# A change to a kernel

A Trainium2 kernel in Tile for eight cores. Each change is traced through the code before it is run; then its result is given, and at the end why.

## The inputs

From the reference program:

~~~python
kernel_name = 'mk_flamingo_gated_d1_seqx_r4_ab5aec'
~~~

The reference program's inputs, by name, type and shape, before any split over the cores:

~~~text
x: bfloat16 [4, 512, 512]
ctx_2048: bfloat16 [4, 1024, 512]
g_xattn: bfloat16 [1]
g_ffn: bfloat16 [1]
L0_xattn_wq: bfloat16 [512, 512]
L0_xattn_bq: bfloat16 [512]
L0_xattn_wkv: bfloat16 [1024, 512]
L0_xattn_bkv: bfloat16 [1024]
L0_xattn_wp: bfloat16 [512, 512]
L0_xattn_bp: bfloat16 [512]
L0_ffn_gate_w: bfloat16 [512, 1536]
L0_ffn_up_w: bfloat16 [512, 1536]
L0_ffn_down_w: bfloat16 [1536, 512]
L0_ffn_gate_scale: bfloat16 [1536]
L0_ffn_up_scale: bfloat16 [1536]
L0_ffn_down_scale: bfloat16 [512]
~~~

## The kernel

This version passes the check below.

~~~python
from contextlib import ExitStack
import concourse.bass as bass
from concourse import mybir
from concourse.libnrt import PhysicalAddress, get_dma_mask_from_physical
from concourse.masks import make_identity
from concourse.replica_groups import logical_to_physical_core_id
FP = mybir.dt.float32
BF = mybir.dt.bfloat16
U16 = mybir.dt.uint16
I32 = mybir.dt.int32
ACT = mybir.ActivationFunctionType
ALU = mybir.AluOpType
AX = mybir.AxisListType
PSUM = bass.MemoryType.PSUM
SUM_LO, SUM_HI = 1e-20, 1e25
MAGIC = 12582912.0
SCALE = 1.0 / (32.0 ** 0.5)
ALL8 = ("core_a", "core_b", "hbm")
BATCH = ("core_a", "core_b")
def input_shard_spec():
    return {
        "x": (BATCH, "hbm", None),
        "ctx_2048": (BATCH, "hbm", None),
        "L0_xattn_wq": ("hbm", None),
        "L0_xattn_bq": ("hbm",),
        "L0_xattn_wp": (ALL8, None),
        "L0_ffn_gate_w": (BATCH, "hbm"),
        "L0_ffn_up_w": (BATCH, "hbm"),
        "L0_ffn_down_w": (None, ALL8),
        "L0_ffn_gate_scale": ("hbm",),
        "L0_ffn_up_scale": ("hbm",),
        "L0_ffn_down_scale": (ALL8,),
    }
def _phys(arm, r):
    return logical_to_physical_core_id(arm.logical - arm.logical % 8 + r, arm.node_id_4)
def _target(arm, r):
    ph = _phys(arm, r)
    pa = PhysicalAddress.from_phys(ph, node_id=arm.node_id_4)
    return dict(
        pid=pa.pnc,
        routing_id=pa.rid,
        dma_engine_mask=get_dma_mask_from_physical(arm.pa.phys, ph),
    )
def _count(arm, src, dst):
    return bin(get_dma_mask_from_physical(_phys(arm, src), _phys(arm, dst))).count("1")
def kernel(tc, ins, outs):
    nc = tc.nc
    out = outs[0]
    V, S, G, T = nc.vector, nc.scalar, nc.gpsimd, nc.tensor
    POOL = mybir.EngineType.Pool
    with ExitStack() as st:
        sb = st.enter_context(tc.tile_pool(name="sb", bufs=1))
        wk = st.enter_context(tc.tile_pool(name="wk", bufs=2))
        pp = st.enter_context(tc.tile_pool(name="pp", bufs=4))
        ps = st.enter_context(tc.tile_pool(name="ps", bufs=1, space=PSUM))
        def s_tile():
            return ps.tile([128, 2, 512], FP, tag="s", bufs=2, name="s")
        def b_tile(dt=FP):
            return ps.tile([128, 512] if dt == FP else [128, 1024], dt, tag="b", bufs=3, name="b")
        ctx_sb = sb.tile([128, 4, 512], BF, name="ctx_sb")
        cv = ins["ctx_2048"].rearrange("a (t p) c -> p (a t) c", p=128)
        x_sb = sb.tile([128, 2, 512], BF, name="x_sb")
        xv = ins["x"].rearrange("a (t p) c -> p (a t) c", p=128)
        wq_sb = sb.tile([128, 2, 512], BF, name="wq_sb")
        wkv_sb = sb.tile([128, 4, 512], BF, name="wkv_sb", tag="wkv_sb")
        S.dma_start(out=ctx_sb[:, 0:2], in_=cv[:, 0:2])
        nc.sync.dma_start(out=x_sb[:, 0], in_=xv[:, 0])
        wqv = ins["L0_xattn_wq"].rearrange("(t p) c -> p t c", p=128)
        nc.sync.dma_start(out=wq_sb[:, 0], in_=wqv[:, 0])
        S.dma_start(out=ctx_sb[:, 2:4], in_=cv[:, 2:4])
        spid = nc.sync.partition_id()
        h256 = (spid % 2) * 256
        wkv = ins["L0_xattn_wkv"]
        bkv = ins["L0_xattn_bkv"]
        bk_sb = sb.tile([128, 2], BF, name="bk_sb")
        bq_sb = sb.tile([128, 2], BF, name="bq_sb")
        bv_b = sb.tile([128, 256], BF, name="bv_b")
        bp_b = sb.tile([128, 512], BF, name="bp_b")
        g_b = sb.tile([128, 2], BF, name="g_b")
        wp_sb = sb.tile([64, 512], BF, name="wp_sb")
        gud = sb.tile([128, 2304], BF, name="gud")
        sc_b = sb.tile([128, 1600], BF, name="sc_b")
        nc.sync.dma_start(out=wkv_sb[:, 0:2], in_=wkv[bass.ds(h256, 256), :].rearrange("(t p) c -> p t c", p=128))
        nc.sync.dma_start(out=bk_sb[:], in_=bkv[bass.ds(h256, 256)].rearrange("(t p) -> p t", p=128))
        nc.sync.dma_start(out=bq_sb[:], in_=ins["L0_xattn_bq"].rearrange("(t p) -> p t", p=128))
        nc.sync.dma_start(out=wq_sb[:, 1], in_=wqv[:, 1])
        nc.sync.dma_start(out=wkv_sb[:, 2:4], in_=wkv[bass.ds(h256 + 512, 256), :].rearrange("(t p) c -> p t c", p=128))
        nc.sync.dma_start(out=x_sb[:, 1], in_=xv[:, 1])
        nc.sync.dma_start(out=gud[:, 0:768], in_=ins["L0_ffn_gate_w"][:, :])
        nc.sync.dma_start(out=gud[:, 768:1536], in_=ins["L0_ffn_up_w"][:, :])
        nc.sync.dma_start(out=sc_b[:, 0:768], in_=ins["L0_ffn_gate_scale"][:].partition_broadcast(128))
        nc.sync.dma_start(out=sc_b[:, 768:1536], in_=ins["L0_ffn_up_scale"][:].partition_broadcast(128))
        nc.sync.dma_start(out=wp_sb[:], in_=ins["L0_xattn_wp"][:, :])
        nc.sync.dma_start(out=gud[:, 1536:2304].rearrange("p (c o) -> p c o", c=12),
                          in_=ins["L0_ffn_down_w"].rearrange("(c p) o -> p c o", p=128))
        nc.sync.dma_start(out=sc_b[:, 1536:1600], in_=ins["L0_ffn_down_scale"][:].partition_broadcast(128))
        nc.sync.dma_start(out=g_b[:, 1:2], in_=ins["g_ffn"][:].partition_broadcast(128))
        nc.sync.dma_start(out=g_b[:, 0:1], in_=ins["g_xattn"][:].partition_broadcast(128))
        nc.sync.dma_start(out=bv_b[:], in_=bkv[bass.ds(h256 + 512, 256)].partition_broadcast(128))
        nc.sync.dma_start(out=bp_b[:], in_=ins["L0_xattn_bp"][:].partition_broadcast(128))
        ms = tc.manual_schedule(engines={mybir.EngineType.PE, mybir.EngineType.Activation, mybir.EngineType.DVE, mybir.EngineType.Pool})
        ms.__enter__()
        junk = sb.tile([128, 512], BF, name="junk")
        V.memset(junk[:], 1.0)
        warm = sb.tile([128, 1], FP, name="warm")
        V.memset(warm[:], 0.0)
        S.activation(warm[:], warm[:], ACT.Tanh)
        ident = sb.tile([128, 128], BF, name="ident")
        make_identity(nc, ident[:])
        ones = sb.tile([128, 1], BF, name="ones")
        V.memset(ones[:], 1.0)
        magic = sb.tile([128, 1], FP, name="magic")
        V.memset(magic[:], MAGIC)
        onef = sb.tile([128, 1], FP, name="onef")
        V.memset(onef[:], 1.0)
        mhalf = sb.tile([128, 1], FP, name="mhalf")
        V.memset(mhalf[:], -0.5)
        tg = sb.tile([128, 2], FP, name="tg")
        bkf = sb.tile([128, 2], FP, name="bkf")
        bqf = sb.tile([128, 2], FP, name="bqf")
        ctxS = sb.tile([128, 4, 512], BF, name="ctxS")
        ctxR = sb.tile([128, 4, 512], BF, name="ctxR")
        xT = [sb.tile([128, 4, 128], BF, name=f"xT{t}") for t in range(2)]
        xR = [sb.tile([128, 4, 128], BF, name=f"xR{t}") for t in range(2)]
        payp = sb.tile([128, 4, 64], BF, name="payp")
        payg = sb.tile([128, 1536], BF, name="payg")
        payd = sb.tile([128, 12, 64], BF, name="payd")
        allp = sb.tile([128, 8, 256], BF, name="allp")
        allg = sb.tile([128, 8, 1536], BF, name="allg")
        alld = sb.tile([128, 8, 768], BF, name="alld")
        oS = [sb.tile([128, 256], BF, name=f"oS{t}") for t in range(2)]
        og = [sb.tile([128, 512], BF, name=f"og{t}") for t in range(2)]
        oR = [o[:, 256:512] for o in og]
        fin = [sb.tile([128, 512], BF, name=f"fin{t}") for t in range(2)]
        land0 = sb.tile([128, 8, 512], BF, name="land0")
        land1 = [sb.tile([128, 8, 256], BF, name=f"land1{t}") for t in range(2)]
        oS2 = [sb.tile([128, 256], BF, name=f"oS2{t}") for t in range(2)]
        og2 = [sb.tile([128, 512], BF, name=f"og2{t}") for t in range(2)]
        oR2 = [o[:, 256:512] for o in og2]
        fin2 = [sb.tile([128, 512], BF, name=f"fin2{t}") for t in range(2)]
        land2 = [sb.tile([128, 8, 512], BF, name=f"land2{t}") for t in range(2)]
        bad1 = sb.tile([1, 16], FP, name="bad1")
        bad8 = sb.tile([1, 8, 16], FP, name="bad8")
        cc = st.enter_context(tc.collective(
            replica_groups=[list(range(8))],
            shared_outs=[ctxR[:], xR[0][:], xR[1][:], allp[:], allg[:], alld[:], oR[0], oR[1],
                         land0[:], land1[0][:], land1[1][:],
                         bad8[:], oR2[0], oR2[1], land2[0][:], land2[1][:]],
            sems=16,
        ))
        s_c, s_x0, s_x1, s_wp, s_wg, s_wd, s_o0, s_o1, s_f0, s_f1, s_f2, s_bad, s_p0, s_p1, s_g0, s_g1 = cc.sems
        def pair_send(dst, src, sem):
            for arm in tc.SwitchCoreId([POOL]):
                me = arm.logical % 8
                cc.remote_dma(dst, src, remote_sem=sem, **_target(arm, me ^ 1))
                cc.wait_inc(sem, _count(arm, me ^ 1, me), acquire=[dst])
        def transpose4(dst, src_blocks, copier):
            n = src_blocks[0].shape[0]
            p = b_tile(BF)
            for k in range(4):
                T.transpose(p[:, k * n:(k + 1) * n], src_blocks[k], ident[:n, :n])
            copier(dst, p[:, 0:4 * n].rearrange("p (k n) -> p k n", k=4))
        def vcopy(o, i):
            V.tensor_copy(o, i)
        def acopy(o, i):
            S.activation(o, i, ACT.Copy)
        def ctx_tile(t):
            transpose4(ctxS[:, :, t * 128:(t + 1) * 128], [ctx_sb[:, t, k * 128:(k + 1) * 128] for k in range(4)], acopy)
        def ln_stats(src, tag):
            stt = wk.tile([128, 6], FP, name=f"st{tag}", tag="bnst")
            V.bn_stats(stt[:], src)
            return ln_rstd(stt[:], tag)
        def ln_rstd(stt, tag):
            mv = sb.tile([128, 2], FP, name=f"mv{tag}")
            V.bn_aggr(mv[:], stt)
            ve = sb.tile([128, 1], FP, name=f"ve{tag}")
            V.tensor_scalar(ve[:], mv[:, 1:2], 1e-5, None, op0=ALU.add)
            rstd = sb.tile([128, 1], FP, name=f"rstd{tag}")
            G.tensor_tensor(rstd[:], ve[:], mhalf[:], op=ALU.pow)
            return mv[:, 0:1], rstd
        def quant(dst, src, scl, sx, first=None, rest=None):
            rest = rest or V
            n, w = src.shape[0], src.shape[1]
            a = wk.tile([128, 512], FP, name="qa", tag="qa")
            if first is S:
                S.activation(a[:n, :w], src, ACT.Identity, bias=magic[:n], scale=scl)
            else:
                V.tensor_scalar(a[:n, :w], src, scl, MAGIC, op0=ALU.mult, op1=ALU.add)
            b = wk.tile([128, 512], FP, name="qb", tag="qb")
            rest.tensor_scalar(b[:n, :w], a[:n, :w], MAGIC + 127.0, MAGIC - 127.0, op0=ALU.min, op1=ALU.max)
            if sx is None:
                rest.tensor_scalar(dst, b[:n, :w], MAGIC, None, op0=ALU.subtract)
            else:
                rest.tensor_scalar(dst, b[:n, :w], MAGIC, sx, op0=ALU.subtract, op1=ALU.mult)
        xst = {}
        def x_stats(t):
            mean, rstd = ln_stats(x_sb[:, t], f"x{t}")
            xc = wk.tile([128, 512], FP, name="xc", tag="xc")
            V.tensor_scalar(xc[:], x_sb[:, t], mean, None, op0=ALU.subtract)
            am = sb.tile([128, 1], FP, name=f"am{t}")
            V.tensor_reduce(am[:], xc[:], axis=AX.X, op=ALU.max, apply_absolute_value=True)
            xst[t] = rstd, xc, am
        def x_quant(t):
            rstd, xc, am = xst[t]
            sx = sb.tile([128, 1], FP, name=f"sx{t}")
            V.tensor_scalar(sx[:], am[:], rstd[:], 1.0 / 127.0, op0=ALU.mult, op1=ALU.mult)
            V.tensor_scalar(sx[:], sx[:], 1e-8, None, op0=ALU.max)
            iv = sb.tile([128, 1], FP, name=f"iv{t}")
            V.reciprocal(iv[:], sx[:])
            V.tensor_scalar(iv[:], iv[:], rstd[:], None, op0=ALU.mult)
            xd = wk.tile([128, 512], BF, name="xd", tag="xd")
            quant(xd[:], xc[:], iv[:], sx[:])
            xst[t] = xd
        def x_out(t):
            transpose4(xT[t][:], [xst[t][:, k * 128:(k + 1) * 128] for k in range(4)], vcopy)
            pair_send(xR[t][:], xT[t][:], (s_x0, s_x1)[t])
        wqT = sb.tile([128, 4, 256], BF, name="wqT")
        wqs, wqi, wqd = [], [], []
        def wq_stats(j):
            am = sb.tile([128, 1], FP, name=f"wam{j}")
            V.tensor_reduce(am[:], wq_sb[:, j], axis=AX.X, op=ALU.max, apply_absolute_value=True)
            sw = sb.tile([128, 1], FP, name=f"wqs{j}")
            V.tensor_scalar(sw[:], am[:], 1.0 / 127.0, 1e-8, op0=ALU.mult, op1=ALU.max)
            iv = sb.tile([128, 1], FP, name=f"wiv{j}")
            V.reciprocal(iv[:], sw[:])
            wqs.append(sw)
            wqi.append(iv)
        def wq_quant(j, rest):
            wd = sb.tile([128, 512], BF, name=f"wd{j}")
            quant(wd[:], wq_sb[:, j], wqi[j][:], None, S if j == 0 else V, rest)
            wqd.append(wd)
        def wq_out(j):
            transpose4(wqT[:, :, j * 128:(j + 1) * 128], [wqd[j][:, k * 128:(k + 1) * 128] for k in range(4)], vcopy)
        wkvT = sb.tile([128, 4, 512], BF, name="wkvT")
        def wkv_tile(t, copier):
            transpose4(wkvT[:, :, t * 128:(t + 1) * 128], [wkv_sb[:, t, k * 128:(k + 1) * 128] for k in range(4)], copier)
        kT = [sb.tile([128, 1024], BF, name=f"kT{j}") for j in range(2)]
        qT = [sb.tile([128, 4, 128], BF, name=f"qT{j}") for j in range(2)]
        vS = sb.tile([128, 8, 8, 33], BF, name="vS")
        G.memset(vS[:, :, :, 32:33], 1.0)
        def ctx_rhs(half, k):
            return (ctxS, ctxR)[half][:, k, :]
        def k_proj(j, half, act):
            p = b_tile()
            for k in range(4):
                T.matmul(p[:], wkvT[:, k, j * 128:(j + 1) * 128], ctx_rhs(half, k), start=(k == 0), stop=(k == 3))
            o = kT[j][:, half * 512:(half + 1) * 512]
            if act:
                S.activation(o, p[:], ACT.Identity, bias=bkf[:, j:j + 1])
            else:
                V.tensor_scalar(o, p[:], bkf[:, j:j + 1], None, op0=ALU.add)
        def q_proj(j, slot):
            src = (xT[0], xR[0], xR[1], xT[1])[slot]
            p = b_tile()
            for k in range(4):
                T.matmul(p[:, 0:128], wqT[:, k, j * 128:(j + 1) * 128], src[:, k, :], start=(k == 0), stop=(k == 3))
            V.tensor_scalar(qT[j][:, slot, :], p[:, 0:128], wqs[j][:], bqf[:, j:j + 1], op0=ALU.mult, op1=ALU.add)
        def v_proj(kp, act):
            p = b_tile()
            for i in range(2):
                half, kk = kp // 2, (kp % 2) * 2 + i
                for k in range(4):
                    T.matmul(p[:, i * 256:(i + 1) * 256], ctx_rhs(half, k)[:, kk * 128:(kk + 1) * 128], wkvT[:, k, 256:512],
                             start=(k == 0), stop=(k == 3))
            o = vS[:, 2 * kp:2 * kp + 2, :, 0:32]
            i = p[:].rearrange("p (c h d) -> p c h d", c=2, h=8)
            if act:
                S.activation(o, i, ACT.Copy)
            else:
                V.tensor_copy(o, i)
        eb = sb.tile([128, 2304], U16, name="eb")
        em = eb[:].bitcast(BF)
        def prep_exp(lo, hi):
            V.tensor_scalar(eb[:, lo:hi], gud[:, lo:hi].bitcast(U16), 0x7F80, None, op0=ALU.bitwise_and)
            V.tensor_scalar(em[:, lo:hi], em[:, lo:hi], 2.0 ** -6, 1.5 * 2.0 ** 20, op0=ALU.max, op1=ALU.mult)
        def round_e4m3(E, lo, hi):
            t1 = wk.tile([128, 768], FP, name="t1", tag="t1")
            E.tensor_tensor(t1[:], gud[:, lo:hi], em[:, lo:hi], op=ALU.add)
            t2 = wk.tile([128, 768], FP, name="t2", tag="t2")
            E.tensor_tensor(t2[:], t1[:], em[:, lo:hi], op=ALU.subtract)
            return t2
        def bcast(dst, src, sem):
            inc = cc.remote_dma_broadcast_einops(dst[:], src, remote_sem=sem, repeat="R p f -> S p R f")
            cc.wait_inc(sem, inc, acquire=[dst[:]])
        def prep_half(E, lo):
            t2 = round_e4m3(E, lo, lo + 768)
            E.tensor_tensor(payg[:, lo:lo + 768], t2[:], sc_b[:, lo:lo + 768], op=ALU.mult)
        def prep_down():
            t2 = round_e4m3(G, 1536, 2304)
            ds2 = sb.tile([128, 64], FP, name="ds2")
            V.tensor_scalar(ds2[:], sc_b[:, 1536:1600], tg[:, 1:2], 0.5, op0=ALU.mult, op1=ALU.mult)
            G.tensor_tensor(payd[:], t2[:].rearrange("p (k i) -> p k i", k=12),
                            ds2[:].unsqueeze(1).broadcast_to([128, 12, 64]), op=ALU.mult)
        def wp_quant():
            am = sb.tile([64, 1], FP, name="wpam")
            V.tensor_reduce(am[:], wp_sb[:], axis=AX.X, op=ALU.max, apply_absolute_value=True)
            sw = sb.tile([64, 1], FP, name="wps")
            V.tensor_scalar(sw[:], am[:], 1.0 / 127.0, 1e-8, op0=ALU.mult, op1=ALU.max)
            iv = sb.tile([64, 1], FP, name="wpiv")
            V.reciprocal(iv[:], sw[:])
            wd = sb.tile([64, 512], BF, name="wpd", tag="wd0")
            quant(wd[:], wp_sb[:], iv[:], sw[:])
            xst["wp"] = wd
        def wp_out():
            transpose4(payp[:], [xst["wp"][:, k * 128:(k + 1) * 128] for k in range(4)], vcopy)
            bcast(allp, payp[:].rearrange("p k n -> p (k n)"), s_wp)
        def gate_w(k, c, base):
            o = base + (c % 6) * 128
            return allg[:, 2 * k + c // 6, o:o + 128]
        def down_w(c, r0, r1):
            return alld[:, r0:r1, c * 64:(c + 1) * 64]
        tiles = [(sl, hp, half) for sl in range(4) for half in range(2) for hp in range(4)]
        s_of, p_of, o_of = {}, {}, {}
        def qk(n):
            sl, hp, half = tiles[n]
            j, r0 = hp // 2, (hp % 2) * 64
            s = s_tile()
            for kk in range(4):
                for hh in range(2):
                    r = r0 + 32 * hh
                    T.matmul(s[:, hh, kk * 128:(kk + 1) * 128],
                             kT[j][r:r + 32, half * 512 + kk * 128: half * 512 + (kk + 1) * 128],
                             qT[j][r:r + 32, sl, :], start=True, stop=True, tile_position=(r, 0))
            s_of[n] = s
        def ex(n):
            p = pp.tile([128, 2, 512], BF, name="p", tag="p")
            S.activation(p[:], s_of.pop(n)[:], ACT.Exp, scale=SCALE)
            p_of[n] = p
        def o_tile():
            return ps.tile([128, 512], FP, tag="o", bufs=1, name="o")
        def o_view(t):
            return t[:, 0:264].rearrange("p (h d) -> p h d", h=8)
        def dummy(t, cols, start=False):
            w = 512 if start else 128
            for _ in range(cols // w):
                T.matmul(t[:, 512 - w:512], junk[:, 0:128], junk[:, 0:w], start=start, stop=True, skip_group_check=True)
        def scale_rows(dst, op, rc):
            t = wk.tile([128, 256], FP, name="on", tag="on")
            V.tensor_tensor(t[:].rearrange("p (h d) -> p h d", h=8), op[:, :, 0:32],
                            rc.unsqueeze(2).broadcast_to([128, 8, 32]), op=ALU.mult)
            V.tensor_tensor(dst, t[:], bv_b[:], op=ALU.add)
        def pv(n):
            sl, hp, half = tiles[n]
            if n % 8 == 0:
                o_of[sl] = o_tile()
            op, p = o_view(o_of[sl]), p_of.pop(n)
            for hh in range(2):
                for kk in range(4):
                    hd = hp * 2 + hh
                    T.matmul(op[:, hd, :], p[:, hh, kk * 128:(kk + 1) * 128], vS[:, half * 4 + kk, hd, :],
                             start=(n % 8 == 0 and hh == 0 and kk == 0), stop=(half == 1 and kk == 3), skip_group_check=True)
        sums = sb.tile([128, 4, 8], FP, name="sums")
        def bad_rows():
            ok = sb.tile([128, 32], FP, name="ok")
            fl = sums[:].rearrange("p s h -> p (s h)")
            V.tensor_scalar(ok[:], fl, SUM_LO, None, op0=ALU.is_ge)
            V.scalar_tensor_tensor(ok[:], fl, SUM_HI, ok[:], op0=ALU.is_le, op1=ALU.mult)
            okm = sb.tile([128, 1], FP, name="okm")
            V.tensor_reduce(okm[:], ok[:], axis=AX.X, op=ALU.min)
            bad = sb.tile([128, 1], BF, name="bad")
            V.tensor_scalar(bad[:], okm[:], -1.0, 1.0, op0=ALU.mult, op1=ALU.add)
            V.memset(bad1[:], 0.0)
            return bad
        def bad_send(bad):
            pc = o_tile()
            T.matmul(pc[0:1, 0:1], bad[:], ones[:], start=True, stop=True)
            V.tensor_copy(bad1[:, 0:1], pc[0:1, 0:1])
            inc = cc.remote_dma_broadcast_einops(bad8[:], bad1[:], remote_sem=s_bad, repeat="R p f -> S p R f")
            cc.wait_inc(s_bad, inc, acquire=[bad8[:]])
        def bad_sum():
            nbad = sb.tile([1, 1], I32, name="nbad")
            tot = sb.tile([1, 1], FP, name="tot")
            V.tensor_reduce(tot[:], bad8[:], axis=AX.XY, op=ALU.add)
            V.tensor_copy(nbad[:], tot[:])
            return nbad
        ocs = {}
        def norm_copy(sl):
            oc = ocs[sl] = wk.tile([128, 8, 33], FP, name="oc", tag="oc")
            V.tensor_copy(oc[:], o_view(o_of[sl]))
        def norm(sl, dst):
            oc = ocs[sl]
            rc = wk.tile([128, 8], FP, name="rc", tag="rc")
            V.reciprocal(rc[:], oc[:, :, 32])
            scale_rows(dst, oc, rc[:])
            V.tensor_copy(sums[:, sl, :], oc[:, :, 32])
        def norm_last(sl, dst):
            op = o_view(o_of[sl])
            rc = wk.tile([128, 8], FP, name="rc", tag="rc")
            V.reciprocal(rc[:], op[:, :, 32])
            scale_rows(dst, op, rc[:])
            S.activation(sums[:, sl, :], op[:, :, 32], ACT.Copy)
        wr = {}
        mode = {"late": False, "tail": False, "hold": False}
        def wp_rel():
            wpr = wr[0] = sb.tile([128, 4, 512], BF, name="wpr", tag="wkv_sb")
            hh = (wr["pid"] % 2) * 128
            src = allp
            for i in range(2):
                for e in range(2):
                    off = (hh + e * 64) if i == 0 else (128 - hh + e * 64)
                    G.tensor_copy(wpr[:, 2 * i + e, :].rearrange("p (r o) -> p r o", r=8), src[:, :, bass.ds(off, 64)])
        def block(t, og, dst, v=""):
            am2 = sb.tile([128, 2], FP, name=f"oam2{v or t}")
            for i in ((0, 1) if t == 0 else (1, 0)):
                V.tensor_reduce(am2[:, i:i + 1], og[:, i * 256:(i + 1) * 256], axis=AX.X, op=ALU.max, apply_absolute_value=True)
                yield 0
            so = sb.tile([128, 1], FP, name=f"so{v or t}")
            V.tensor_tensor(so[:], am2[:, 0:1], am2[:, 1:2], op=ALU.max)
            V.tensor_scalar(so[:], so[:], 1.0 / 127.0, 1e-8, op0=ALU.mult, op1=ALU.max)
            iv = sb.tile([128, 1], FP, name=f"oiv{v or t}")
            V.reciprocal(iv[:], so[:])
            yield 0
            oq = wk.tile([128, 512], BF, name="oq", tag="xd")
            quant(oq[:], og[:], iv[:], None)
            V.tensor_scalar(so[:], so[:], tg[:, 0:1], None, op0=ALU.mult)
            yield 0
            yield 0
            oT = sb.tile([128, 4, 128], BF, name=f"oT{v or t}", tag=f"oT{0 if v else t}")
            transpose4(oT[:], [oq[:, k * 128:(k + 1) * 128] for k in range(4)], vcopy)
            yield 512
            yield 0
            nh = 2 if t else 1
            cw = [slice(h * 512 // nh, (h + 1) * 512 // nh) for h in range(nh)]
            x1 = sb.tile([128, 512], FP, name=f"x1{v or t}", tag=f"x1{0 if v else t}")
            stt = wk.tile([128, 2, 6], FP, name=f"stx{v or t}", tag="bnst2")
            pr = [b_tile() for _ in cw]
            for h, cols in enumerate(cw):
                for k in range(4):
                    T.matmul(pr[h][:, cols], oT[:, k, :], wr[0][:, k, cols], start=(k == 0), stop=(k == 3))
            for h, cols in enumerate(cw):
                V.scalar_tensor_tensor(x1[:, cols], pr[h][:, cols], so[:], xb[t][:, cols], op0=ALU.mult, op1=ALU.add)
            yield 2048
            for h, cols in enumerate(cw):
                V.bn_stats(stt[:, h, :], x1[:, cols])
            mean, rstd = ln_rstd(stt[:, 0:nh, :], f"f{v or t}")
            yield 0
            xn = wk.tile([128, 512], BF, name="xn", tag="xd")
            V.tensor_scalar(xn[:], x1[:], mean, rstd[:], op0=ALU.subtract, op1=ALU.mult)
            yield 0
            xnT = sb.tile([128, 4, 128], BF, name=f"xnT{v or t}", tag=f"xnT{0 if v else t}")
            transpose4(xnT[:], [xn[:, k * 128:(k + 1) * 128] for k in range(4)], vcopy)
            yield 512
            yield 0
            fu = sb.tile([128, 12, 128], BF, name=f"fu{v or t}", tag=f"fu{0 if v else t}")
            for g in range(3):
                at = 3 if t == 0 and g == 0 else 1
                if mode["late"]:
                    s = ps.tile([128, 512], FP, tag="s", bufs=2, name="sg")
                    pw = (s[:], b_tile()[:])
                else:
                    pw = (b_tile()[:], b_tile()[:])
                for w, base in ((0, 0), (1, 768)):
                    for c4 in range(4):
                        for k in range(4):
                            T.matmul(pw[w][:, c4 * 128:(c4 + 1) * 128], gate_w(k, g * 4 + c4, base), xnT[:, k, :],
                                     start=(k == 0), stop=(k == 3))
                        if c4 == at and w == 1 and mode["late"] and t == 0:
                            th = pp.tile([128, 512], FP, name="th", tag="p")
                            S.activation(th[:], pw[0], ACT.Tanh, scale=0.5)
                            gs = pp.tile([128, 512], FP, name="gs", tag="p")
                            S.activation(gs[:], pw[0], ACT.Copy)
                            tt = wk.tile([128, 512], FP, name="tt", tag="t2")
                            S.activation(th[:], th[:], ACT.Identity, bias=onef[:])
                            G.tensor_tensor(tt[:], th[:], gs[:], op=ALU.mult)
                        elif c4 == at and w == 1:
                            th = wk.tile([128, 512], FP, name="th", tag="qa")
                            S.activation(th[:], pw[0], ACT.Tanh, scale=0.5)
                            tt = wk.tile([128, 512], FP, name="tt", tag="qb")
                            V.scalar_tensor_tensor(tt[:], th[:], 1.0, pw[0], op0=ALU.add, op1=ALU.mult)
                        if c4 == 3 and w == 1 and mode["late"] and t == 0:
                            us = wk.tile([128, 512], FP, name="us", tag="t1")
                            S.activation(us[:], pw[1], ACT.Copy)
                            G.tensor_tensor(fu[:, g * 4:(g + 1) * 4, :].rearrange("p c n -> p (c n)"), us[:], tt[:], op=ALU.mult)
                        elif c4 == 3 and w == 1:
                            V.tensor_tensor(fu[:, g * 4:(g + 1) * 4, :].rearrange("p c n -> p (c n)"), pw[1], tt[:], op=ALU.mult)
                        yield 512
            yield -1
            ph = [b_tile() for _ in range(nh)]
            for c0, c1 in (((0, 8), (8, 12)) if t else ((0, 12),)):
                for h in range(nh):
                    cols = slice(h * 512 // nh, (h + 1) * 512 // nh)
                    for c in range(c0, c1):
                        T.matmul(ph[h][:, cols], fu[:, c, :], down_w(c, h * 8 // nh, (h + 1) * 8 // nh), start=(c == 0), stop=(c == 11))
                        if c < 11:
                            yield 512 // nh
                    if c1 == 12:
                        V.tensor_tensor(dst[:, cols], ph[h][:, cols], x1[:, cols], op=ALU.add)
                        yield 1
        def final_send(land, src, sem):
            for arm in tc.SwitchCoreId([POOL]):
                me = arm.logical % 8
                cc.remote_dma(land[:, me, :], src, remote_sem=sem, **_target(arm, 0))
                if me == 0:
                    cc.wait_inc(sem, sum(_count(arm, r, 0) for r in range(8)), acquire=[land[:]])
        def store(land, t, cols):
            with tc.If(spid == 0):
                nc.sync.dma_start(out=out.rearrange("b n c -> (b n) c").rearrange("(r q p) c -> q p r c", r=8, q=2)[t][:, :, cols],
                                  in_=land[:])
        own0, own1 = og[0][:, 0:256], og[1][:, 0:256]
        xb = []
        def run(gens, budget):
            done = 0
            while gens and done < budget and not (mode["tail"] and mode["hold"]):
                c = next(gens[0], None)
                if c is None:
                    gens.pop(0)
                elif c == 0:
                    break
                elif c < 0:
                    mode["hold"] = mode["tail"]
                else:
                    done += c
            return done
        wt = o_tile()
        dummy(wt, 3072, True)
        ctx_tile(0)
        ctx_tile(1)
        x_stats(0)
        wq_stats(0)
        dummy(wt, 512, True)
        ctx_tile(2)
        ctx_tile(3)
        pair_send(ctxR[:], ctxS[:], s_c)
        x_quant(0)
        V.tensor_copy(bkf[:], bk_sb[:])
        V.tensor_copy(bqf[:], bq_sb[:])
        dummy(wt, 1024, True)
        wkv_tile(0, acopy)
        wq_quant(0, V)
        k_proj(0, 0, True)
        wkv_tile(1, acopy)
        x_out(0)
        wq_out(0)
        wkv_tile(2, acopy)
        wkv_tile(3, acopy)
        k_proj(1, 0, True)
        wq_stats(1)
        wq_quant(1, V)
        dummy(wt, 1024, True)
        q_proj(0, 0)
        wq_out(1)
        qk(0)
        qk(1)
        prep_exp(0, 768)
        prep_half(G, 0)
        def late_consts():
            for t in range(2):
                b = sb.tile([128, 512], FP, name=f"xb{t}")
                V.scalar_tensor_tensor(b[:], bp_b[:], tg[:, 0:1], x_sb[:, t], op0=ALU.mult, op1=ALU.add)
                xb.append(b)
        def first(n):
            if n == 0:
                v_proj(0, False)
                prep_exp(768, 1536)
                x_stats(1)
                prep_half(G, 768)
            elif n == 1:
                k_proj(1, 1, True)
                v_proj(1, False)
                x_quant(1)
            elif n == 2:
                S.activation(tg[:], g_b[:], ACT.Tanh)
                v_proj(2, False)
            elif n == 3:
                v_proj(3, False)
                x_out(1)
                bcast(allg, payg[:], s_wg)
            elif n == 4:
                q_proj(0, 1)
                q_proj(1, 1)
                prep_exp(1536, 2304)
                return 1024
            elif n == 5:
                wp_quant()
                prep_down()
            elif n == 8:
                wp_out()
                wr["pid"] = G.partition_id()
                bcast(alld, payd[:].rearrange("p k i -> p (k i)"), s_wd)
                late_consts()
                return 256
            elif n in (11, 12):
                for j in range(2):
                    q_proj(j, n - 9)
                return 1024
            return 0 if n > 4 else 2048
        gens = []
        blk1 = block(1, og[1], fin[1])
        for n in range(34):
            if n < 32:
                ex(n)
            if n == 0:
                k_proj(0, 1, True)
                q_proj(1, 0)
            if n + 2 < 32:
                qk(n + 2)
            m = n - 2
            done = first(n)
            if m >= 0:
                pv(m)
                if m == 16:
                    gens.append(block(0, og[0], fin[0]))
                if m == 23:
                    norm_copy(2)
                if m == 29:
                    mode["late"] = True
                if m not in (29, 30):
                    done += run(gens, 1024 - done)
                if m in (29, 30):
                    pass
                elif m == 23:
                    dummy(b_tile(), 1024 - done, True)
                else:
                    dummy(o_of[tiles[m][0]], (1024 if m % 8 == 7 or m in (24, 25) else 768 if m > 25 else 512) - done)
                if m in (7, 15):
                    norm_copy(m // 8)
                if m == 7:
                    norm(0, own0)
                if m == 15:
                    norm(1, oS[0][:])
                    pair_send(oR[0], oS[0][:], s_o0)
                    wp_rel()
                if m == 25:
                    norm(2, oS[1][:])
                    pair_send(oR[1], oS[1][:], s_o1)
                if m == 29:
                    next(blk1)
        norm_last(3, own1)
        mode["tail"] = True
        wt = o_tile()
        run(gens, 2560)
        budgets = [2560, 1536, 1024, 0, 1024, 2560, 2560, 1024]
        sent, bad = 0, None
        while True:
            c = next(blk1, None)
            if c is None:
                break
            if c == 0 and budgets:
                if len(budgets) == 3:
                    mode["hold"] = False
                want = budgets.pop(0)
                got = run(gens, want)
                if got < want and len(budgets) < 4:
                    dummy(wt, min(1024, want - got), True)
            if not gens and not sent:
                sent = 1
                final_send(land0, fin[0][:], s_f0)
            if len(budgets) == 3 and bad is None:
                bad = bad_rows()
            if len(budgets) == 2 and bad is not True:
                bad_send(bad)
                bad = True
                wt = o_tile()
            if c == 1:
                if sent == 1:
                    final_send(land1[0], fin[1][:, 0:256], s_f1)
                else:
                    final_send(land1[1], fin[1][:, 256:512], s_f2)
                sent += 1
        nbad = bad_sum()
        store(land0, 0, slice(0, 512))
        store(land1[0], 1, slice(0, 256))
        store(land1[1], 1, slice(256, 512))
        ms.__exit__(None, None, None)
        def exact(sl, dst):
            op = o_view(o_tile())
            for hd in range(8):
                j, r = hd // 4, (hd % 4) * 32
                s = s_tile()
                for half in range(2):
                    T.matmul(s[:, half, :], qT[j][r:r + 32, sl, :], kT[j][r:r + 32, half * 512:(half + 1) * 512],
                             start=True, stop=True, tile_position=(r, 0))
                mx = wk.tile([128, 1], FP, name="mx", tag="mx")
                V.tensor_reduce(mx[:], s[:], axis=AX.XY, op=ALU.max)
                V.tensor_scalar(mx[:], mx[:], -SCALE, None, op0=ALU.mult)
                p = pp.tile([128, 2, 512], BF, name="p", tag="p")
                S.activation(p[:], s[:], ACT.Exp, bias=mx[:], scale=SCALE)
                tp = b_tile(BF)
                for kc in range(8):
                    T.transpose(tp[:, kc * 128:(kc + 1) * 128], p[:, kc // 4, (kc % 4) * 128:(kc % 4 + 1) * 128], ident[:])
                pT = pp.tile([128, 8, 128], BF, name="pT", tag="p")
                V.tensor_copy(pT[:].rearrange("p k q -> p (k q)"), tp[:])
                for kc in range(8):
                    T.matmul(op[:, hd, :], pT[:, kc, :], vS[:, kc, hd, :], start=(kc == 0 and hd == 0), stop=(kc == 7),
                             skip_group_check=True)
            rc = wk.tile([128, 8], FP, name="rc", tag="rc")
            V.reciprocal(rc[:], op[:, :, 32])
            scale_rows(dst, op, rc[:])
        flag = nc.values_load(nbad[0:1, 0:1], min_val=0, max_val=1024)
        with tc.If(flag > 0):
            exact(1, oS2[0][:])
            pair_send(oR2[0], oS2[0][:], s_p0)
            exact(2, oS2[1][:])
            pair_send(oR2[1], oS2[1][:], s_p1)
            exact(0, og2[0][:, 0:256])
            exact(3, og2[1][:, 0:256])
            for t, sem in ((0, s_g0), (1, s_g1)):
                for _ in block(t, og2[t], fin2[t], "x"):
                    pass
                final_send(land2[t], fin2[t][:], sem)
                store(land2[t], t, slice(0, 512))
~~~

## The check

Each version is built for the chip and then run in the instruction-level simulator with its race detector on. The run must end, and the outputs must be finite and agree with the reference within bounds. A version can fail by a data race, a semaphore race, a deadlock, NaN or inf, wrong values, a read of memory that it has not written, or a refusal by the build. The simulator fills memory that was never written with NaN and refuses most reads of bytes that still belong to an earlier tile. Tile gives a tile its slot at its first write; tiles of one tag take their slots in the order in which the code first writes them, while other ready work may be reordered; a deadlock over slots is found when the kernel is built. The race detector takes semaphore waits and drains, with what follows from them, as order. Queue order serves between TensorE's matmuls and transposes, except in the row-tile case below; on another engine it does not order a compute instruction's write after an earlier compute instruction's read, whatever the distance. It also counts as data races, when nothing orders them, two engines on one PSUM bank and 32-partition quadrant, reads included; two matmuls from different row tiles of one tiling mode into one bank and quadrant; and two Pool instructions in which different Q7 cores both read or both write the same 16 partitions, the cores being counted from each operand's start partition. A wait on an engine's compute instruction covers its earlier compute instructions. Most reads of SBUF or PSUM bytes last written under another tensor's name are refused, padding included.

## Change 1, to the kernel above

~~~diff
--- before.py
+++ after.py
@@ -390,7 +390,7 @@
             scale_rows(dst, op, rc[:])
             S.activation(sums[:, sl, :], op[:, :, 32], ACT.Copy)
         wr = {}
-        mode = {"late": False, "tail": False, "hold": False}
+        mode = {"late": False, "tail": False, "hold": False, "go": False}
         def wp_rel():
             wpr = wr[0] = sb.tile([128, 4, 512], BF, name="wpr", tag="wkv_sb")
             hh = (wr["pid"] % 2) * 128
@@ -457,9 +457,13 @@
                         if c4 == at and w == 1 and mode["late"] and t == 0:
                             th = pp.tile([128, 512], FP, name="th", tag="p")
                             S.activation(th[:], pw[0], ACT.Tanh, scale=0.5)
+                            tt = wk.tile([128, 512], FP, name="tt", tag="t2")
+                            if g == 2:
+                                V.scalar_tensor_tensor(tt[:], th[:], 1.0, pw[0], op0=ALU.add, op1=ALU.mult)
+                                yield 512
+                                continue
                             gs = pp.tile([128, 512], FP, name="gs", tag="p")
                             S.activation(gs[:], pw[0], ACT.Copy)
-                            tt = wk.tile([128, 512], FP, name="tt", tag="t2")
                             S.activation(th[:], th[:], ACT.Identity, bias=onef[:])
                             G.tensor_tensor(tt[:], th[:], gs[:], op=ALU.mult)
                         elif c4 == at and w == 1:
@@ -507,7 +511,7 @@
                 elif c == 0:
                     break
                 elif c < 0:
-                    mode["hold"] = mode["tail"]
+                    mode["hold"] = mode["tail"] and not mode["go"]
                 else:
                     done += c
             return done
@@ -629,7 +633,7 @@
         mode["tail"] = True
         wt = o_tile()
         run(gens, 2560)
-        budgets = [2560, 1536, 1024, 0, 1024, 2560, 2560, 1024]
+        budgets = [2560, 1024, 512, 0, 1536, 2560, 2560, 1024]
         sent, bad = 0, None
         while True:
             c = next(blk1, None)
@@ -637,7 +641,7 @@
                 break
             if c == 0 and budgets:
                 if len(budgets) == 3:
-                    mode["hold"] = False
+                    mode["hold"], mode["go"] = False, True
                 want = budgets.pop(0)
                 got = run(gens, want)
                 if got < want and len(budgets) < 4:
~~~

### Trace

1. The diff, in order.
 - `mode` gains `"go": False`, a Python flag.
 - `block`, late branch, t=0: `tt` (wk, tag t2) is created before `gs`. For g=2 one Vector `scalar_tensor_tensor` reads `th` and PSUM `pw[0]`, then `yield 512; continue`. `gs` (tag p), the ACT Copy, the ACT Identity and the Pool multiply vanish for g=2.
 - `run`: hold becomes `mode["tail"] and not mode["go"]`.
 - `budgets` entries 2, 3 and 5 go from 1536, 1024, 1024 to 1024, 512, 1536.
 - The release line also sets `go`.

2. Does `continue` lose work or a yield? It binds to `for c4`, since the k loop has ended. For g=2, `at` is 1, so the skipped tail is `if c4 == 3 and w == 1`, false at c4=1, and the skipped yield is replaced by an equal one. Trips c4=2 and 3 of w=1 still run, and `us` and `fu` are produced at c4=3. Nothing is lost.

3. Is the value the same? Old: `th+1` on ACT, times `gs` = copy of `pw[0]`, on Pool. New: `(th + 1.0) * pw[0]`. These are the same product in fp32, and the result feeds the same `fu` multiply.

4. Is the new operand set legal? `th` is SBUF fp32, `pw[0]` is PSUM fp32, `tt` is SBUF fp32. The Trainium skill's PSUM page allows a VectorE instruction one PSUM tensor input; there is one. All start at partition 0.

5. Can ACT and Vector, or TensorE and Vector, meet in that bank? For g=2 `pw[0]` is `sg` in tag s. ACT's Tanh reads it and writes `th`; Vector reads `th`, so it waits for the Tanh. No later ACT instruction touches `pw[0]`. TensorE meanwhile writes `pw[1]`, a tag-b tile in another bank. The next tile in that s slot (block 1's `sg`) waits for the release, which includes the Vector read. The question closes on the `th` dependency.

6. Block 0's progress, by hand. It enters at m=16. Zeros stop m=16 to 20; m=21 gives 512 then 0; m=22 gives 2048; m=23 and 24 give zeros; m=25 gives 512 then 0. At m=26, 27, 28 and 31 two g yields each: 8, which is g=0. Its `at` is 3, so the late branch is taken at m=31 with `gs` still present. `run(gens, 2560)`: g=1 yields 1 to 5.

7. Block 1 spends its first zero at m=29, leaving eight for `budgets`.
 - Pop 1 (2560): g=1 yields 6 to 8, g=2 yields 1 and 2.
 - Pop 2 (1024): 3, 4. Pop 3 (512): 5. Pop 4: none.
 - Pop 5 (1536): 6, 7, 8, stopping exactly, before -1. Formerly -1 was met here and held.
 - Pop 6: three entries remain, so hold=False and go=True; -1 arrives and sets hold to `True and not True` = False. Then 5×512, c=0 to 4.
 - Pop 7: c=5 to 9.
 - Pop 8: c=10, then c=11 with the add and yield 1; got 513 is below 1024, the generator ends and is popped.
 So `not gens and not sent` fires `final_send(land0, …)` before block 1's first `c == 1`. Without `go`, pop 6 would have stopped; with it the down projection finishes.

8. Could slots of tag b close a cycle (3 slots)? g=2's `pw[1]` is first written at yield 5 (pop 3) and last read at yield 8 (pop 5). Between them block 1 takes one transpose tile, consumed at once. `pr` takes two after pop 5, when `pw[1]` has all its readers issued. `ph` (one) spans pops 6 to 8, beside the single `xnT` tile. At most two are live together, so no cycle forms.

9. Tags t2, t1, p. `tt` lives from yield 6 to 8, both in pop 5; earlier t2 users were read by Pool at g=0 and g=1, issued before. `th` takes one p slot and `gs` none. `tt` fits the 768-wide slot. `fu`'s Pool multiply now waits on Vector and ACT, both issued earlier.

10. `wt`. At pop 5 got equals want, so that dummy is gone, and the tail's first `wt` is never written. A tile takes its slot at first write, so it takes none. `bad_send`'s `pc` now follows `norm_last`'s readers directly, through the release of the single o slot. The later `wt` is likewise unwritten: at pop 8, 511 // 512 is 0.

11. The exact branch runs `block` with late still true, so it takes the new path too; it ignores yields, and the same dependencies hold.

12. Forecast: no fault was found. The riskiest new access is Vector's read of `pw[0]` beside ACT's Tanh, closed by `th` being that instruction's first input.

Verdict before the run: it passes the check (chance of passing: 90 in 100).

### Result

The version passed the check.

## Why change 1 passed

A near version read memory that it had not written, or went out of bounds:

~~~text
concourse.bass_interp.WorkerFailure: Worker process crashed during simulation: 1 (exit code 1)
Worker 1 raised RuntimeError: Attempt to read data for sbuf tensor land0_182 (id: 45) accessed memory that's uninitialized
~~~

From that version to this one:

~~~diff
--- before.py
+++ after.py
@@ -391,5 +391,5 @@
             S.activation(sums[:, sl, :], op[:, :, 32], ACT.Copy)
         wr = {}
-        mode = {"late": False, "tail": False, "hold": False}
+        mode = {"late": False, "tail": False, "hold": False, "go": False}
         def wp_rel():
             wpr = wr[0] = sb.tile([128, 4, 512], BF, name="wpr", tag="wkv_sb")
@@ -512,5 +512,5 @@
                     break
                 elif c < 0:
-                    mode["hold"] = mode["tail"]
+                    mode["hold"] = mode["tail"] and not mode["go"]
                 else:
                     done += c
@@ -642,5 +642,5 @@
             if c == 0 and budgets:
                 if len(budgets) == 3:
-                    mode["hold"] = False
+                    mode["hold"], mode["go"] = False, True
                 want = budgets.pop(0)
                 got = run(gens, want)
~~~

The likeliest break was the hand-over of block 0 to `final_send(land0, fin[0][:], s_f0)`. With the new budgets, block 0's eight g=2 yields end exactly when pop 5's 1536 is spent, so its `yield -1` is met in pop 6, after the `len(budgets) == 3` line has already released the hold. Before the change the `-1` came in pop 5, ahead of that release.

`mode["hold"] = mode["tail"] and not mode["go"]` now evaluates to False, so pops 6 to 8 finish the down projection (5, 5 and 2 of the 12 values of `c`), `gens` empties, and `if not gens and not sent` sends land0 before `store`.

The near version differs only in `go`. There the late `-1` sets hold to True after its only release, and `run` does nothing more. `gens` never empties, so no land0 send and no `wait_inc` for it exists. `store(land0, 0, slice(0, 512))` then reads bytes nobody wrote, which the message names: `land0_182`, "uninitialized". The deciding rule, the refused read of unwritten memory, comes from the message; the cause is in the code.

The new Vector read of `pw[0]` follows ACT's Tanh through `th`.

On a chip. No chip run of this version is shown, and a pass in the simulator leaves that open.

The trace in hindsight. The forecast was right. Step 7 decided it: a recount gives `-1` in pop 6, hold False, then c=0 to 4, c=5 to 9, and c=10 and 11, with land0 sent before block 1's first `c == 1`. It says that without `go` pop 6 "would have stopped", which the near run bears out; it does not carry this on to the unsent land0. Nine zeros in block 1, eight after `next(blk1)`, match the eight budgets. The pass settles, for the simulator, the slot question of step 8 and the unwritten `wt` of step 10.

To carry over. When budgets of a hand-written interleaving change, recount which pop meets each hold marker relative to the line that releases it: a hold set after its only release leaves the generator unfinished and its send unissued.
